# A change to a kernel

A Trainium2 kernel in raw Bass. Each change is traced through the code before it is run; then its result is given, and at the end why.

## The inputs

From the reference program:

~~~python
kernel_name = 'mk_macaron_d1_jaxref_r4_7e7b45'
_drawn_inputs = setup_inputs
def setup_inputs(seed: int=0):
    np.random.seed(seed)
    _w = jnp.asarray
    def _L0_attn_setup():
        import jax, jax.numpy as jnp
        import numpy as np
        DT = 0.01
        DAMP_MIN = 0.0005
        BATCH, SEQ, D_IN, N_STATE = (16, 512, 256, 128)
        key = jax.random.key(seed)
        k1, k2, k3, k4, k5 = jax.random.split(key, 5)
        u = jax.random.normal(k1, (BATCH, SEQ, D_IN), jnp.float32)
        A_real = jnp.minimum(jax.random.normal(k2, (N_STATE,), jnp.float32) * 0.1 - DAMP_MIN, -DAMP_MIN)
        A_imag = jax.random.normal(k3, (N_STATE,), jnp.float32)
        B = jax.random.normal(k4, (N_STATE, D_IN), jnp.float32) * 0.02
        C = jax.random.normal(k5, (D_IN, N_STATE), jnp.float32) * 0.02
        return {'u': u, 'A_real': A_real, 'A_imag': A_imag, 'B': B, 'C': C}
    _L0_attn_in = _L0_attn_setup()
    def _L0_ffn_setup():
        import jax, jax.numpy as jnp
        import numpy as np
        B, S, D, E, F = (2, 512, 256, 8, 1024)
        key = jax.random.key(seed)
        ks = jax.random.split(key, 4)
        return {'hidden_states': jax.random.normal(ks[0], (B, S, D), dtype=jnp.float32), 'Wr': jax.random.normal(ks[1], (D, E), dtype=jnp.float32) * (1.0 / np.sqrt(D)), 'W1': jax.random.normal(ks[2], (E, D, F), dtype=jnp.float32) * (1.0 / np.sqrt(D)), 'b1': jnp.zeros((E, F), dtype=jnp.float32), 'W2': jax.random.normal(ks[3], (E, F, D), dtype=jnp.float32) * (1.0 / np.sqrt(F)), 'b2': jnp.zeros((E, D), dtype=jnp.float32)}
    _L0_ffn_in = _L0_ffn_setup()
    _d = {'L0_attn_u': _L0_attn_in['u'], 'L0_attn_A_real': _L0_attn_in['A_real'], 'L0_attn_A_imag': _L0_attn_in['A_imag'], 'L0_attn_B': _L0_attn_in['B'], 'L0_attn_C': _L0_attn_in['C'], 'L0_ffn_Wr': _L0_ffn_in['Wr'], 'L0_ffn_W1': _L0_ffn_in['W1'], 'L0_ffn_b1': _L0_ffn_in['b1'], 'L0_ffn_W2': _L0_ffn_in['W2'], 'L0_ffn_b2': _L0_ffn_in['b2']}
    _x0 = _d['L0_attn_u']
    _d['L0_attn_u'] = jax.random.normal(jax.random.fold_in(jax.random.key(seed), 1), (1, 4096, 256), dtype=_x0.dtype)
    del _x0
    return _d
def setup_inputs(seed=0):
    import zlib
    import numpy as np
    out = dict(_drawn_inputs(seed))
    spreads = {'L0_ffn_b1': (0.0, 0.279), 'L0_ffn_b2': (0.0, 0.1)}
    factors = {}
    for name, (base, spread) in spreads.items():
        noise = np.random.default_rng([zlib.crc32(name.encode()), seed]).standard_normal(out[name].shape)
        drawn = base * np.exp(spread * noise) if base else spread * noise
        out[name] = jnp.asarray(drawn.astype(out[name].dtype))
    for name, factor in factors.items():
        out[name] = (out[name] * factor).astype(out[name].dtype)
    return out
~~~

## The kernel

This version passes the check below. Parts that the changes do not touch are left out, as marked.

~~~python
# ... lines 1 to 3 stand in the diff
F32 = mybir.dt.float32
F16 = mybir.dt.float16
BF16 = mybir.dt.bfloat16
I32 = mybir.dt.int32
U32 = mybir.dt.uint32
U8 = mybir.dt.uint8
ALU = mybir.AluOpType
ACT = mybir.ActivationFunctionType
AX = mybir.AxisListType.X
ABSMAX = bass.bass_isa.ReduceOp.absmax
P = 128
T = 4096
D = 256
DC = D // P
E = 8
F = 1024
FC = F // P
N = 128
NJ = T // P
CH = 512
CT = CH // P
NC = T // CH
NT = NJ + E - 1
NTE = NT + NT % 2
PAIRS = 2
RW = D + 2
NB = E + 1
GR = 8
RING = 6
EPS = 1e-5
DT = 0.01
BIG = 8192.0
# ... lines 36 to 43 left out
NW = 2 * E
class Chain:
    def __init__(self, engine, sem):
        self.engine, self.sem, self.n = engine, sem, 0
    def link(self, instruction):
        instruction.then_inc(self.sem, 1)
        self.n += 1
        self.engine.wait_ge(self.sem, self.n)
def macaron(nc, A):
# ... lines 53 to 55 left out
    x2_dram = nc.dram_tensor("x_after_ssm", [T, D], F32, kind="Internal").ap()
    ctx = ExitStack()
    with ctx:
        def sb(name, shape, dt=F32):
            return ctx.enter_context(nc.sbuf_tensor(name, shape, dt))
        def sem(name):
            return ctx.enter_context(nc.semaphore(name))
        ARENA = 15872
        big = sb("weights_arena", [P, 2 * E * WB + 4 * ARENA], U8)
        iota_r = sb("iota_r", [P, P])
        part = sb("part", [P, 1])
        part_i = sb("part_i", [P, 1], I32)
        iota_i = sb("iota_i", [P, P], I32)
        ident = sb("ident", [P, P])
        earlier = sb("earlier", [P, P], BF16)
        ones = sb("ones", [P, P], BF16)
        one = sb("one", [P, 1])
        rev = sb("rev", [P, E])
        iota_h = sb("iota_h", [P, P], F16)
        token_h = sb("token_h", [P, NJ, PAIRS], F16)
        token_i = sb("token_i", [P, NJ], I32)
        mhalf = sb("mhalf", [P, NJ])
        wr = sb("wr", [P, DC, E])
        wrc = sb("wrc", [P, DC, NB])
        bt = sb("bt", [P, DC, N])
        ct = sb("ct", [P, D + NB])
        b1t = sb("b1t", [P, E * FC])
        ev = sb("ev", [P, 24])
        turn = sb("turn", [P, 2, CH])
        back = sb("back", [P, 2, CH])
        rho = sb("rho", [P, 1])
        state = sb("state", [P, 2])
# ... lines 88 to 98 left out
        logits = sb("logits", [P, NJ, E])
        records = sb("records", [P, NJ, 4])
        shift, rstd, halfp = (records[:, :, k] for k in range(3))
        nmean = sb("nmean", [P, NJ])
        m2 = sb("m2", [P, NJ])
        sorti = sb("sorti", [P, NT, 3], I32)
        eid = sb("eid", [P, NT], I32)
        def view(at, *shape, dt=F32):
            size = 1
            for s in shape:
                size *= s
            words = size // 2 if dt in (F16, BF16) else size
            assert at + words <= ARENA
            a = big[:, 2 * E * WB + 4 * at:2 * E * WB + 4 * (at + words)].bitcast(dt)
            names = "abcd"[:len(shape)]
            if len(shape) == 1:
                return a
            return a.rearrange("p (" + " ".join(names) + ") -> p " + " ".join(names),
                               **{n: s for n, s in zip(names, shape)})
        xall = view(0, NC, CT, D)
        xt = [view(8192 + k * DC * CH, DC, CH) for k in range(2)]
        xstat = view(10240, NJ, 6)
        xmv = view(10432, NJ, 2)
        xve = view(10496, NJ)
# ... lines 123 to 135 stand in the diff
        og = [view(6144 + k * RW, RW) for k in range(2)]
        xg = [view(8192 + k * D, D) for k in range(RING)]
        xng = [view(9728 + k * D, D) for k in range(2)]
        xts = [view(10240 + k * 256, 2, DC, P, dt=F16) for k in range(2)]
        xs = view(0, NJ, RW)
        uns = [view(NJ * RW + k * CT * D, CT, D) for k in range(2)]
        uts = [view(NJ * RW + 2 * CT * D + k * DC * CH, DC, CH) for k in range(2)]
        zz = view(NJ * RW + 2 * CT * D + 2 * DC * CH, 2, CH)
        zb = view(NJ * RW + 2 * CT * D + 2 * DC * CH + 2 * CH, 2, CH)
# ... lines 145 to 150 stand in the diff
        rs = sb("rs", [P, NJ])
        nb = sb("nb", [P, NJ])
        sd = sb("sd", [P, NJ])
        lpart = sb("lpart", [P, CT, E])
        junk = sb("junk", [P, D], BF16)
        banks = ctx.enter_context(nc.psum_tensor("banks", [P, 8 * 512], F32))
        bank = [banks[:, 512 * k:512 * (k + 1)] for k in range(8)]
        dumps = [iota_i[:].bitcast(BF16), junk[:], bank[3][:, 0:D], bank[3][:, D:2 * D]]
        ybanks = banks[:, 4 * 512:8 * 512].rearrange("p (i w) -> p i w", i=CT)
        par_in = sem("par_in")
        xload = [sem(f"xload{c}") for c in range(NC)]
        wload = [sem(f"wload{t}") for t in range(NW)]
        iota_done = sem("iota_done")
        const_done = sem("const_done")
        par_t = sem("par_t")
        par_sb = sem("par_sb")
        dve_chain = sem("dve_chain")
        pool_chain = sem("pool_chain")
        rho_in = sem("rho_in")
        rho_out = sem("rho_out")
        ext_t = sem("ext_t")
        a_stats = sem("a_stats")
        a_nb = sem("a_nb")
        a_t = sem("a_t")
        a_xt = sem("a_xt")
        a_lg = sem("a_lg")
        a_ve = sem("a_ve")
        w_sum = sem("w_sum")
        w_sc = sem("w_sc")
# ... lines 180 to 185 stand in the diff
        inv_done = sem("inv_done")
        S = {}
        for ph in (1, 2):
            S[ph] = {k: sem(f"{k}_{ph}") for k in (
                "diff exps top onehot counts rec_ready rec_stored vals row rowused sorted_sb sorted_all b2in xn turned "
                "xt_hi xt m1 gelu h_hi hsplit m2 o_chain o").split()}
# ... lines 192 to 199 stand in the diff
        x1_chunks = x1_dram.rearrange("(n i p) d -> n p i d", p=P, i=CT)
        x2_chunks = x2_dram.rearrange("(n i p) d -> n p i d", p=P, i=CT)
        def in_slot(k):
            return len(range(k, NT, RING))
# ... lines 204 to 211 left out
            a = big[:, (2 * e + which + LAG) * WB:(2 * e + which + LAG + 1) * WB].bitcast(F32)
            return a if which == 0 else a.rearrange("p (f d) -> p f d", f=FC)
        braw = view(14336, D)
        craw = view(14592, DC, N)
# ... lines 216 to 222 stand in the diff
            def load_x(c):
                sp.dma_start(xall[:, c], u_chunks[c]).then_inc(xload[c], 16)
            load_x(0)
            sp.dma_start(wr[:], A["L0_ffn_Wr"].rearrange("(c p) e -> p c e", p=P)).then_inc(par_in, 16)
            sp.dma_start(araw[:, 0:1], A["L0_attn_A_real"].unsqueeze(1)).then_inc(par_in, 16)
            sp.dma_start(araw[:, 1:2], A["L0_attn_A_imag"].unsqueeze(1)).then_inc(par_in, 16)
            sp.dma_start(braw, A["L0_attn_B"]).then_inc(par_in, 16)
            sp.dma_start(craw, A["L0_attn_C"].rearrange("(c p) n -> p c n", p=P)).then_inc(par_in, 16)
            sp.dma_start(b1raw, A["L0_ffn_b1"].rearrange("e (c p) -> (e c) p", p=P)).then_inc(par_in, 16)
            for c in (1, 2):
                load_x(c)
            for e in range(E):
                for c in {1: (3, 4, 5), 2: (6, 7)}.get(e, ()):
                    load_x(c)
                if e >= E - 2:
                    sp.wait_ge(a_t, (e - E + 3) * NC // 2)
                    sp.wait_ge(a_stats, (e - E + 3) * NC // 2)
                for which, W in enumerate((W1, W2)):
                    at = (2 * e + which + LAG) * WB
# ... lines 242 to 252 stand in the diff
                sp.wait_ge(S[ph]["rec_ready"], 1)
                sp.dma_start(rec_dram[ph].rearrange("(p j) k -> p j k", p=P), records[:]).then_inc(S[ph]["rec_stored"], 16)
            store_records(1)
            load_b2(1)
            for k in range(RING):
                sp.wait_ge(S[1]["scat"][k], 16 * in_slot(k))
            for c in range(NC):
# ... lines 260 to 268 stand in the diff
        def _(pool):
            chain = Chain(pool, pool_chain)
            pool.iota(iota_i[:], [[1, P]], base=0, channel_multiplier=0).then_inc(iota_done, 1)
            pool.iota(part_i[:], [[0, 1]], base=0, channel_multiplier=1).then_inc(iota_done, 1)
            pool.memset(mhalf[:], -0.5).then_inc(iota_done, 1)
            pool.wait_ge(iota_done, 3)
            pool.iota(token_i[:], [[P, NJ]], base=-(T // 2), channel_multiplier=1).then_inc(iota_done, 1)
            pool.wait_ge(rho_in, 1)
            pool.tensor_tensor(ev[:, 13:14], ev[:, 12:13], mhalf[:, 0:1], ALU.pow).then_inc(rho_out, 1)
            pool.wait_ge(a_ve, 1)
            chain.link(pool.tensor_tensor(rstd, xve, mhalf[:], ALU.pow))
            pool.tensor_tensor(shift, xneg, rstd, ALU.mult).then_inc(a_nb, 1)
            def ffn(ph, src, dst):
                s = S[ph]
# ... lines 283 to 289 stand in the diff
                        pool.wait_ge(s["o"], q - RING + 1)
                    for to, source, index in ((xg[k], table, 0), (recf[:, k, :], rec_dram[ph], 1)):
                        if index == 1 and q == 0:
                            pool.wait_ge(s["sorted_all"], 1)
                            pool.wait_ge(s["rec_stored"], 16)
                        pool.indirect_dma_start(to, None, source, bass.IndirectOffsetOnAxis(
# ... lines 296 to 302 left out
                    fetch(q)
                for q in range(NT):
                    scatter(q)
# ... lines 306 to 324 stand in the diff
            def turned_x(c):
                act.wait_ge(a_t, c + 1)
                if c >= 2:
                    act.wait_ge(a_lg, c - 1)
                for d in range(DC):
                    last = act.copy(xt[c % 2][:, d, :], bank[2 * (c % 2) + d][:])
                last.then_inc(a_xt, 1)
            def row_sums(e, which):
                act.wait_ge(wload[2 * e + which], 16)
                src = raw(e, which)
                to = dump if which == 0 else dump.rearrange("p (f d) -> p f d", f=FC)
# ... lines 336 to 338 left out
                act.activation(to, src, ACT.Abs, accum_out=wsum[:, n:n + 1]).then_inc(w_sum, 1)
            def high_part(e, which):
                hi, lo = weight_parts(e, which)
                n = 2 * e + which
                act.wait_ge(w_sc, e + 1)
                if e >= 2:
                    act.wait_ge(w_lo, n - LAG + 1)
# ... lines 346 to 352 stand in the diff
            turned_x(2)
            row_sums(0, 1)
            turned_x(3)
# ... lines 356 to 372 left out
                high_part(e, 1)
                if e == 3:
                    odds(1)
# ... lines 376 to 382 stand in the diff
                        act.wait_ge(s["turned"], q - 1)
                    act.wait_ge(s["gath"][q % RING], q // RING * 32 + 32)
                    act.activation(xng[q % 2], xg[q % RING], ACT.Identity, bias=recf[:, q % RING, 0:1],
                                   scale=recf[:, q % RING, 1:2]).then_inc(s["xn"], 1)
                experts = {}
                def high_x(q):
                    e = experts[q] = act.value_load(eid[0:1, q:q + 1], min_val=0, max_val=E - 1)
                    act.wait_ge(s["turned"], q + 1)
                    if q >= 2:
                        act.wait_ge(s["xt"], q - 1)
                        act.wait_ge(s["m1"], q * 2 - 2)
# ... lines 394 to 403 stand in the diff
                        act.wait_ge(s["m1"], q * 2 + half + 1)
                        if half == 0 and q >= 2:
                            act.wait_ge(s["hsplit"], q * 2 - 2)
                        for f in range(half * 4, half * 4 + 4):
                            src = bank[2 * (q % 2) + half][:, (f % 4) * P:(f % 4 + 1) * P]
                            last = act.activation(hb[q % 2][:, f, :], src, ACT.Gelu,
                                                  bias=b1t[:, bass.ds(e * FC + f, 1)], scale=inv1[:, bass.ds(e, 1)])
                        last.then_inc(s["gelu"], 1)
                    if q + 2 < NT:
                        high_x(q + 2)
                    if q + 3 < NT:
                        norm(q + 3)
# ... lines 416 to 422 stand in the diff
                    j = c * CT + i
                    act.activation(uns[c % 2][:, i, :], xs[:, j, 0:D], ACT.Identity, bias=nb[:, j:j + 1],
                                   scale=rs[:, j:j + 1]).then_inc(s_un, 1)
# ... lines 426 to 432 stand in the diff
            def squares(c):
                act.wait_ge(s_x2, c + 1)
                act.wait_ge(s_nm, c + 1)
                if c >= 1:
                    act.wait_ge(s_sq, c)
                for i in range(CT):
                    j = c * CT + i
                    last = act.activation(dumps[i], xs[:, j, 0:D], ACT.Square, bias=nmean[:, j:j + 1],
                                          accum_out=m2[:, j:j + 1])
                last.then_inc(s_sq, 1)
# ... lines 443 to 447 left out
            for c in range(NC):
                if c + 2 < NC:
                    turned(c + 2)
                if c + 3 < NC:
# ... lines 452 to 454 left out
            squares(NC - 1)
# ... lines 456 to 458 left out
        def _(dve):
            chain = Chain(dve, dve_chain)
            link = chain.link
# ... lines 462 to 472 stand in the diff
            link(dve.memset(records[:, :, 3], 0.0))
            dve.tensor_copy(token_h[:, 0:NJ // 2, :], nmean[:, 0:NJ // 2].unsqueeze(2).to_broadcast([P, NJ // 2, PAIRS]))
            dve.tensor_scalar(token_h[:, NJ // 2:NJ, :],
                              nmean[:, NJ // 2:NJ].unsqueeze(2).to_broadcast([P, NJ // 2, PAIRS]), 1.0, None, ALU.add)
            dve.memset(wrc[:, :, E], 1.0 / D)
            def entry_stats(c):
                dve.wait_ge(xload[c], 16)
                for i in range(CT):
                    last = dve.bn_stats(xstat[:, c * CT + i, :], xall[:, c, i, :])
# ... lines 482 to 486 left out
            def weight_scales(e):
# ... lines 488 to 492 left out
                dve.reciprocal(wscale[:, two], wmag[:, two]).then_inc(w_sc, 1)
# ... lines 494 to 501 left out
            for c in range(DC):
                dve.scalar_tensor_tensor(wrc[:, c, 0:E], bank[5][:, E * FC:E * FC + E], -1.0 / D, wr[:, c, :], ALU.mult,
                                         ALU.add).then_inc(par_sb, 1)
# ... lines 505 to 508 left out
            dve.tensor_copy(ct[:, 0:D], bank[4][:, DC * N:DC * N + D]).then_inc(par_sb, 1)
# ... lines 510 to 528 left out
            dve.scalar_tensor_tensor(col(12), col(11), col(11), col(16), ALU.mult, ALU.add).then_inc(rho_in, 1)
# ... lines 530 to 551 left out
            def product_scales():
                of = lambda t, k: t[:, 0:NW].rearrange("p (e k) -> p k e", k=2)[:, k, :]
# ... lines 554 to 565 left out
            ej = lambda a: a.rearrange("p (e j) -> p e j", e=E)
            swap = lambda a: a.rearrange("p (e j) -> p j e", e=E)
            over_e = lambda a: a.unsqueeze(2).to_broadcast([P, NJ, E])
            top = rt[5][:, 0:NJ]
            first = rt[5][:, NJ:2 * NJ]
            pos = rt[5][:, 2 * NJ:3 * NJ]
            tile = rt[5][:, 3 * NJ:4 * NJ]
            small = lambda k: rt[5][:, 5 * NJ + 8 * k:5 * NJ + 8 * k + 8]
            cnt, tiles, tend, base = small(0), small(1), small(2), small(3)
            onehot = rt[3][:, 0:E * NJ // 2].bitcast(BF16)
            def route_choose(ph):
                s = S[ph]
                link(dve.tensor_reduce(top, logits[:], AX, ALU.max))
                link(dve.tensor_tensor(je(rt[2]), logits[:], over_e(top), ALU.is_equal))
                link(dve.tensor_tensor(je(rt[2]), je(rt[2]), rev[:].unsqueeze(1).to_broadcast([P, NJ, E]), ALU.mult))
                link(dve.tensor_reduce(first, je(rt[2]), AX, ALU.max))
                dve.tensor_tensor(je(onehot), rev[:].unsqueeze(1).to_broadcast([P, NJ, E]), over_e(first),
                                  ALU.is_equal).then_inc(s["onehot"], 1)
                dve.tensor_tensor(je(rt[0]), logits[:], over_e(top), ALU.subtract).then_inc(s["top"], 1)
# ... lines 585 to 620 stand in the diff
                                  token_h[:].unsqueeze(2).to_broadcast([P, NJ, NTE // PAIRS, PAIRS]), ALU.mult) \
                    .then_inc(S[ph]["vals"], 1)
            def route_rows(ph, g):
                of = slice(GR * g, GR * g + GR)
                dve.tensor_tensor(
                    onerow[:, of, :].rearrange("p j (k t) -> p j k t", t=PAIRS),
                    iota_h[:].rearrange("p (k t) -> p k t", t=PAIRS).unsqueeze(1).to_broadcast([P, GR, P // PAIRS, PAIRS]),
                    place_h[:, 0, of, :].unsqueeze(2).to_broadcast([P, GR, P // PAIRS, PAIRS]), ALU.is_equal) \
# ... lines 629 to 645 stand in the diff
                number = bank[1][:, 0:NT]
                upper, empty, token, high = (view(12928 + NTE * k, NT) for k in range(4))
                dve.tensor_scalar(empty, number, 0.0, BIG, ALU.is_equal, ALU.mult)
                link(dve.tensor_scalar(upper, number, 0.0, None, ALU.is_gt))
                link(dve.tensor_tensor(token, number, upper, ALU.subtract))
                link(dve.scalar_tensor_tensor(token, token, float(T // 2), empty, ALU.add, ALU.add))
                dve.tensor_scalar(sorti[:, :, 0], token, float(T - 1), None, ALU.min).then_inc(s["sorted_sb"], 1)
                dve.wait_ge(s["sorted_sb"], 1)
                dve.tensor_scalar(sorti[:, :, 1], sorti[:, :, 0], P - 1, 5, ALU.bitwise_and, ALU.arith_shift_left)
                dve.tensor_copy(sorti[:, :, 2], token)
                link(dve.tensor_scalar(high.bitcast(I32), sorti[:, :, 0], 7, None, ALU.arith_shift_right))
# ... lines 657 to 663 stand in the diff
                    src = bank[6 + q % 2][:, 0:DC * P].rearrange("p (c t) -> p c t", c=DC)
                    sc = xscale[:, bass.ds(e, 1)]
                    dve.wait_ge(s["xt_hi"], q + 1)
                    dve.scalar_tensor_tensor(xts[q % 2][:, 1], src, sc, xts[q % 2][:, 0], ALU.mult, ALU.subtract) \
                        .then_inc(s["xt"], 1)
                def split_h(q):
                    sc = hscale[:, bass.ds(experts[q], 1)]
                    if q >= 2:
                        dve.wait_ge(s["m2"], q - 1)
                    for half in range(2):
# ... lines 674 to 678 left out
                        dve.scalar_tensor_tensor(hs[q % 2][:, 1, f, :], hb[q % 2][:, f, :], sc,
                                                 hs[q % 2][:, 0, f, :], ALU.mult, ALU.subtract).then_inc(s["hsplit"], 1)
                def result(q):
# ... lines 682 to 684 left out
                    dve.wait_ge(s["m2"], q + 1)
# ... lines 686 to 724 left out
            dve.tensor_scalar(xve, xmv[:, :, 1], EPS, None, ALU.add).then_inc(a_ve, 1)
# ... lines 726 to 728 left out
            dve.wait_ge(a_lg, NC)
# ... lines 730 to 749 left out
            route_owners(1)
# ... lines 751 to 756 left out
            bounds_up()
            low_part(7, 0)
            product_scales()
# ... lines 760 to 781 stand in the diff
                    scan = dve.tensor_tensor_scan(zz[:, part_of, :], rho[:].to_broadcast([P, CH]), zz[:, part_of, :],
                                                  state[:, part_of:part_of + 1], ALU.mult, ALU.add)
                scan.then_inc(s_scan, 1)
                if c >= 1:
# ... lines 786 to 796 stand in the diff
                dve.tensor_tensor(hr[c % 2], zb[:, 0, :], zb[:, 1, :], ALU.add).then_inc(s_hr, 1)
            logits_of(NC - 1)
            dve.wait_ge(s_lg, NC)
# ... lines 800 to 816 stand in the diff
                pe.transpose(bank[4][:, DC * N + c * P:DC * N + (c + 1) * P], craw[:, c, :], ident[:])
            pe.transpose(bank[5][:, 0:E * FC], b1raw, ident[0:E * FC, 0:E * FC])
            for c in range(DC):
                last = pe.matmul(bank[5][:, E * FC:E * FC + E], onesf, wr[:, c, :], start=(c == 0), stop=(c == DC - 1))
            last.then_inc(par_t, 1)
            def turn_rows(src, to, done):
                for d in range(DC):
# ... lines 824 to 832 stand in the diff
                    pe.wait_ge(a_xt, c - 1)
                turn_rows(xall[:, c], bank[2 * (c % 2):2 * (c % 2) + 2], a_t)
            entry_turn(0)
            for c in range(NC):
                if c + 1 < NC:
                    entry_turn(c + 1)
                if c == 0:
                    pe.wait_ge(par_sb, DC)
                    for d in range(DC):
                        last = pe.matmul(bank[7][:, 0:NB], craw[:, d, :], wrc[:, d, :], start=(d == 0), stop=(d == DC - 1))
# ... lines 843 to 850 left out
            def largest_bounds():
                pe.wait_ge(g_in, 1)
                pe.transpose(bank[7][0:NW + E, 0:P], bound[:], ident[:]).then_inc(g_t, 1)
                pe.wait_ge(g_max, 1)
                pe.matmul(bank[7][:, 256:256 + NW + E], gbc[0:NW + E, :], ident[0:NW + E, 0:NW + E], start=True,
                          stop=True).then_inc(g_all, 1)
            def route(ph):
                s = S[ph]
                onehot = rt[3][:, 0:E * NJ // 2].bitcast(BF16)
                pe.wait_ge(s["onehot"], 1)
                if ph == 1:
                    pe.wait_ge(par_sb, 1 + DC)
                by_expert = onehot.rearrange("p (j e) -> p e j", e=E)
                counted = [bank[0][:, 256 * k:256 * k + 256].rearrange("p (e j) -> p e j", e=E) for k in range(2)]
# ... lines 865 to 871 stand in the diff
                    for j in range(GR * g, GR * g + GR):
# ... lines 873 to 880 stand in the diff
                    pe.wait_ge(s["xn"], q + 1)
                    if q >= 2:
                        pe.wait_ge(s["xt"], q - 1)
                    for d in range(DC):
                        last = pe.transpose(bank[6 + q % 2][:, d * P:(d + 1) * P], xng[q % 2][:, d * P:(d + 1) * P],
                                            ident[:])
                    last.then_inc(s["turned"], 1)
                def weights_of(q):
                    return pe.snap(pe.value_load(eid[0:1, q:q + 1], min_val=0, max_val=E - 1) * (2 * WB))
# ... lines 890 to 908 left out
                def product2(q, w):
# ... lines 910 to 922 left out
                    last.then_inc(s["m2"], 1)
# ... lines 924 to 941 left out
            def turn_chunk(c):
                if c >= 1:
                    pe.wait_ge(s_uts, c)
                for i in range(CT):
                    pe.wait_ge(s_un, c * CT + i + 1)
                    for d in range(DC):
                        last = pe.transpose(bank[d][:, i * P:(i + 1) * P], uns[c % 2][:, i, d * P:(d + 1) * P], ident[:])
                last.then_inc(s_ut, 1)
            def into_states(c):
                pe.wait_ge(s_uts, c + 1)
                if c >= 1:
                    pe.wait_ge(s_mod, c)
                for d in range(DC):
# ... lines 955 to 972 stand in the diff
            for c in range(NC):
                if c + 1 < NC:
                    into_states(c + 1)
# ... lines 976 to 982 stand in the diff
          "L0_ffn_b2").split()
def kernel(**inputs):
    import concourse.bacc as bacc
    import numpy as np
    from concourse.bass_utils import run_bass_kernel_spmd
# ... lines 988 to 993 left out
~~~

## The check

Each version is built for the chip and then run in the instruction-level simulator with its race detector on. The run must end, and the outputs must be finite and agree with the reference within bounds. A version can fail by a data race, a semaphore race, a deadlock, NaN or inf, wrong values, a read of memory that it has not written, or a refusal by the build. The simulator fills memory that was never written with NaN and refuses most reads of bytes that still belong to an earlier tile.

## Change 1, to the kernel above

~~~diff
--- before.py
+++ after.py
@@ -1,3 +1,4 @@
+import math
 from contextlib import ExitStack
 import concourse.bass as bass
 from concourse import mybir
@@ -123,13 +124,13 @@
         xneg = view(10528, NJ)
         gbc = view(12608, P)
         onesf = view(13120, P)
-        dump = view(13312, DC * F, dt=BF16)
+        dump = view(14848, DC * F, dt=BF16)
         q1 = view(8320, NJ, NTE, dt=F16)
         sval = view(8960, NJ, NTE, dt=F16)
         place_i = view(9600, 2, NJ, dt=I32)
         place_h = view(9664, 2, NJ, PAIRS, dt=F16)
         onerow = view(10240, NJ, P, dt=F16)
-        rt = [view(14336 + 256 * k, E * NJ) for k in range(6)]
+        rt = [view(13312 + 256 * k, E * NJ) for k in range(6)]
         hb = [view(k * 1024, FC, P) for k in range(2)]
         b2b = view(2048, E * D)
         hs = [view(4096 + k * 1024, 2, FC, P, dt=F16) for k in range(2)]
@@ -145,6 +146,7 @@
         hr = [view(NJ * RW + 2 * CT * D + 2 * DC * CH + 4 * CH + k * CH, CH) for k in range(2)]
         aa = view(11264, 2, CH)
         spare = sb("spare", [P, 1])
+        ln2 = sb("ln2", [P, 1])
         recf = sb("recf", [P, RING, 4])
         stats = sb("stats", [P, 2, 6])
         var1 = sb("var1", [P, NJ])
@@ -180,6 +182,7 @@
         w_hi = sem("w_hi")
         w_lo = sem("w_lo")
         g_in = sem("g_in")
+        owners = sem("owners")
         g_t = sem("g_t")
         g_max = sem("g_max")
         g_all = sem("g_all")
@@ -192,8 +195,9 @@
             S[ph]["gath"] = [sem(f"gath{k}_{ph}") for k in range(RING)]
             S[ph]["scat"] = [sem(f"scat{k}_{ph}") for k in range(RING)]
         s_load = [sem(f"s_load{k}") for k in range(NC)]
-        s_store, s_nb, s_un, s_ut, s_uts, s_g, s_mod, s_hr, s_y, s_lg, s_nm, s_x2, s_sq, s_nb2, s_scan = (
-            sem(n) for n in ("s_store s_nb s_un s_ut s_uts s_g s_mod s_hr s_y s_lg s_nm s_x2 s_sq s_nb2 s_scan").split())
+        s_nb, s_un, s_ut, s_uts, s_g, s_mod, s_hr, s_y, s_lg, s_nm, s_x2, s_sq, s_nb2, s_scan, s_neg, s_lx, s_prod, s_state, s_ext = (
+            sem(n) for n in ("s_nb s_un s_ut s_uts s_g s_mod s_hr s_y s_lg s_nm s_x2 s_sq s_nb2 s_scan s_neg s_lx s_prod s_state s_ext").split())
+        s_stored = [sem(f"s_stored{k}") for k in range(2)]
         W1 = A["L0_ffn_W1"].rearrange("e (c p) f -> e p c f", p=P)
         W2 = A["L0_ffn_W2"].rearrange("e (c p) d -> e p c d", p=P)
         u_chunks = u.rearrange("(n i p) d -> n p i d", p=P, i=CT)
@@ -216,7 +220,7 @@
         b1raw = view(14848, P)[0:E * FC]
         araw = sb("araw", [P, 2])
         NPAR = 6
-        BATCHES = ((0, 1), (1, 3), (3, NC))
+        BATCHES = ((0, 1), (1, 3), (3, 5), (5, NC))
         block = ctx.enter_context(nc.Block())
         @block.sync
         def _(sp):
@@ -242,11 +246,12 @@
                     sp.dma_start(big[:, at:at + WB].bitcast(F32).rearrange("p (c f) -> p c f", c=W.shape[2]), W[e]) \
                         .then_inc(wload[2 * e + which], 16)
             def load_b2(ph):
-                sp.wait_ge(S[ph]["sorted_sb"], 1)
                 if ph == 1:
+                    sp.wait_ge(S[ph]["sorted_sb"], 1)
                     sp.wait_ge(w_lo, 2 * (E - 2) + 2)
                 else:
-                    sp.wait_ge(s_store, 16 * NC)
+                    sp.wait_ge(s_stored[0], 16 * (NC // 2))
+                    sp.wait_ge(s_sq, NC // 2)
                 sp.dma_start(b2b, A["L0_ffn_b2"].rearrange("e d -> (e d)").partition_broadcast(P)) \
                     .then_inc(S[ph]["b2in"], 16)
             def store_records(ph):
@@ -260,9 +265,10 @@
                 sp.dma_start(xs[:, c * CT:(c + 1) * CT, :], x1_chunks[c]).then_inc(s_load[c], 16)
             for c in range(NC):
                 sp.wait_ge(s_x2, c + 1)
-                sp.dma_start(x2_chunks[c], xs[:, c * CT:(c + 1) * CT, 0:D]).then_inc(s_store, 16)
+                sp.dma_start(x2_chunks[c], xs[:, c * CT:(c + 1) * CT, 0:D]).then_inc(s_stored[2 * c // NC], 16)
+                if c == NC - 2:
+                    load_b2(2)
             store_records(2)
-            load_b2(2)
             for k in range(RING):
                 sp.wait_ge(S[2]["scat"][k], 16 * in_slot(k))
         @block.gpsimd
@@ -283,7 +289,8 @@
                 table = src
                 pool.wait_ge(s["sorted_sb"], 1)
                 if ph == 2:
-                    pool.wait_ge(s_store, 16 * NC)
+                    for k in range(2):
+                        pool.wait_ge(s_stored[k], 16 * (NC // 2))
                 def fetch(q):
                     k = q % RING
                     if q >= RING:
@@ -306,19 +313,39 @@
                     if q + RING < NT:
                         fetch(q + RING)
             ffn(1, u, x1_dram)
-            for first, last in BATCHES:
+            def inverse_deviations(k):
+                first, last = BATCHES[k]
                 for c in range(first, last):
                     pool.wait_ge(s_load[c], 16)
                 of = slice(first * CT, last * CT)
-                pool.tensor_scalar(nb[:, of], xs[:, of, D], -1.0, None, ALU.mult)
                 chain.link(pool.tensor_scalar(var1[:, of], xs[:, of, D + 1], EPS, None, ALU.add))
                 chain.link(pool.tensor_tensor(rs[:, of], var1[:, of], mhalf[:, of], ALU.pow))
-                chain.link(pool.tensor_tensor(sd[:, of], rs[:, of], var1[:, of], ALU.mult))
+                pool.wait_ge(s_neg, k + 1)
                 pool.tensor_tensor(nb[:, of], nb[:, of], rs[:, of], ALU.mult).then_inc(s_nb, 1)
+                pool.tensor_tensor(sd[:, of], rs[:, of], var1[:, of], ALU.mult).then_inc(s_nb, 1)
+            def second_norm(of):
+                chain.link(pool.tensor_scalar(m2[:, of], m2[:, of], 1.0 / D, EPS, ALU.mult, ALU.add))
+                chain.link(pool.tensor_tensor(rstd[:, of], m2[:, of], mhalf[:, of], ALU.pow))
+                pool.tensor_tensor(shift[:, of], nmean[:, of], rstd[:, of], ALU.mult).then_inc(s_nb2, 1)
+            zr, zi = zz[:, 0, CH - 1:CH], zz[:, 1, CH - 1:CH]
+            cl, sl = turn[:, 0, CH - 1:CH], turn[:, 1, CH - 1:CH]
+            for k in range(len(BATCHES) - 1):
+                inverse_deviations(k)
+            for c in range(NC - 1):
+                pool.wait_ge(s_scan, c + 1)
+                pool.tensor_tensor(ev[:, 18:19], zr, cl, ALU.mult)
+                pool.tensor_tensor(ev[:, 19:20], zi, cl, ALU.mult)
+                pool.tensor_tensor(ev[:, 20:21], zi, sl, ALU.mult)
+                pool.tensor_tensor(ev[:, 21:22], zr, sl, ALU.mult).then_inc(s_prod, 1)
+                pool.wait_ge(s_prod, c + 1)
+                pool.tensor_tensor(state[:, 0:1], ev[:, 18:19], ev[:, 20:21], ALU.add)
+                pool.tensor_tensor(state[:, 1:2], ev[:, 19:20], ev[:, 21:22], ALU.subtract).then_inc(s_state, 1)
+                if c == 0:
+                    inverse_deviations(len(BATCHES) - 1)
+            pool.wait_ge(s_sq, NC - 1)
+            second_norm(slice(0, NJ - CT))
             pool.wait_ge(s_sq, NC)
-            chain.link(pool.tensor_scalar(m2[:], m2[:], 1.0 / D, EPS, ALU.mult, ALU.add))
-            chain.link(pool.tensor_tensor(rstd, m2[:], mhalf[:], ALU.pow))
-            pool.tensor_tensor(shift, nmean[:], rstd, ALU.mult).then_inc(s_nb2, 1)
+            second_norm(slice(NJ - CT, NJ))
             ffn(2, x2_dram, out)
         @block.scalar
         def _(act):
@@ -346,7 +373,7 @@
                 act.activation(hi, raw(e, which), ACT.Copy, scale=wscale[:, n:n + 1]).then_inc(w_hi, 1)
             def odds(ph):
                 act.wait_ge(S[ph]["diff"], 1)
-                act.activation(rt[1], rt[0], ACT.Exp).then_inc(S[ph]["exps"], 1)
+                act.activation(rt[1], rt[0], ACT.Exp, bias=ln2[:, 0:1]).then_inc(S[ph]["exps"], 1)
             turned_x(0)
             turned_x(1)
             row_sums(0, 0)
@@ -376,7 +403,7 @@
             def ffn(ph):
                 s = S[ph]
                 act.activation(spare[:], mhalf[:, 0:1], ACT.Gelu)
-                act.wait_ge(s["sorted_sb"], 1)
+                act.wait_ge(owners, ph)
                 act.wait_ge(inv_done, 1)
                 def norm(q):
                     if q >= 2:
@@ -394,10 +421,10 @@
                     src = bank[6 + q % 2][:, 0:DC * P].rearrange("p (c t) -> p c t", c=DC)
                     act.activation(xts[q % 2][:, 0], src, ACT.Copy, scale=xscale[:, bass.ds(e, 1)]).then_inc(s["xt_hi"], 1)
                 norm(0)
+                high_x(0)
                 norm(1)
-                high_x(0)
+                high_x(1)
                 norm(2)
-                high_x(1)
                 for q in range(NT):
                     e = experts[q]
                     for half in range(2):
@@ -416,7 +443,7 @@
             ffn(1)
             act.activation(spare[:], mhalf[:, 0:1], ACT.Exp)
             def normalise(c):
-                act.wait_ge(s_nb, 1 + sum(first <= c for first, last in BATCHES[1:]))
+                act.wait_ge(s_nb, 1 + 2 * sum(first <= c for first, last in BATCHES[1:]))
                 if c >= 2:
                     act.wait_ge(s_ut, c - 1)
                 for i in range(CT):
@@ -426,7 +453,7 @@
             def turned(c):
                 act.wait_ge(s_ut, c + 1)
                 if c >= 2:
-                    act.wait_ge(s_lg, c - 1)
+                    act.wait_ge(s_lx, c - 1)
                 for d in range(DC):
                     last = act.copy(uts[c % 2][:, d, :], bank[d])
                 last.then_inc(s_uts, 1)
@@ -462,11 +489,14 @@
             dve.wait_ge(iota_done, 4)
             dve.tensor_copy(iota_r[:], iota_i[:])
             link(dve.tensor_copy(part[:], part_i[:]))
-            dve.memset(onesf, 1.0)
             dve.tensor_scalar(ident[:], iota_r[:], part[:], None, ALU.is_equal).then_inc(const_done, 1)
-            dve.tensor_scalar(earlier[:], iota_r[:], part[:], -1.0, ALU.is_gt, ALU.add)
+            dve.tensor_scalar(onesf, iota_r[:], part[:], -1.0, ALU.is_lt, ALU.mult)
+            link(dve.tensor_scalar(gbc, iota_r[:], part[:], BIG, ALU.is_equal, ALU.mult))
+            link(dve.tensor_tensor(earlier[:], onesf, gbc, ALU.add))
             dve.memset(ones[:], 1.0)
+            dve.memset(onesf, 1.0).then_inc(const_done, 1)
             dve.memset(one[:], 1.0)
+            dve.memset(ln2[:], math.log(2.0))
             dve.tensor_scalar(rev[:], iota_r[:, 0:E], -1.0, float(E), ALU.mult, ALU.add)
             dve.tensor_copy(iota_h[:], iota_r[:])
             dve.tensor_copy(nmean[:], token_i[:])
@@ -585,36 +615,30 @@
             def route_odds(ph):
                 s = S[ph]
                 dve.wait_ge(s["top"], 1)
-                dve.wait_ge(a_nb if ph == 1 else s_nb2, 1)
+                dve.wait_ge(a_nb if ph == 1 else s_nb2, ph)
                 dve.tensor_tensor(je(rt[0]), je(rt[0]), over_e(rstd), ALU.mult).then_inc(s["diff"], 1)
             def route_count(ph):
                 s = S[ph]
                 dve.wait_ge(s["counts"], 1)
-                link(dve.tensor_tensor_scan(rt[4], one[:].to_broadcast([P, E * NJ]), bank[0][:, 256:512], 0.0,
-                                            ALU.mult, ALU.add))
-                ends = ej(rt[4])[:, :, NJ - 1]
-                dve.tensor_tensor(rt[2], rt[4], bank[0][:, 0:256], ALU.add)
-                dve.tensor_tensor(cnt[:, 1:E], ends[:, 1:E], ends[:, 0:E - 1], ALU.subtract)
-                link(dve.tensor_copy(cnt[:, 0:1], ends[:, 0:1]))
+                total, before = (ej(bank[0][:, 256 * k:256 * k + 256]) for k in (1, 0))
+                link(dve.tensor_reduce(cnt, total, AX, ALU.add))
                 link(dve.tensor_scalar(tiles.bitcast(I32), cnt, float(P - 1), None, ALU.add))
                 link(dve.tensor_scalar(tend.bitcast(I32), tiles.bitcast(I32), 7, None, ALU.arith_shift_right))
-                link(dve.tensor_copy(tiles, tend.bitcast(I32)))
-                link(dve.tensor_tensor_scan(tend, one[:].to_broadcast([P, E]), tiles, 0.0, ALU.mult, ALU.add))
-                dve.tensor_tensor(cnt, ends, cnt, ALU.subtract)
-                link(dve.tensor_tensor(tiles, tend, tiles, ALU.subtract))
-                link(dve.scalar_tensor_tensor(base, tiles, float(P), cnt, ALU.mult, ALU.subtract))
-                link(dve.tensor_tensor(ej(rt[2]), ej(rt[2]), base.unsqueeze(2).to_broadcast([P, E, NJ]), ALU.add))
-                link(dve.tensor_tensor(ej(rt[2]), ej(rt[2]), onehot.rearrange("p (j e) -> p e j", e=E), ALU.mult))
-                link(dve.tensor_reduce(pos, swap(rt[2]), AX, ALU.add))
+                link(dve.scalar_tensor_tensor(base, tend.bitcast(I32), float(P), cnt, ALU.mult, ALU.subtract))
+                link(dve.tensor_tensor(total[:, 1:E, 0], total[:, 1:E, 0], base[:, 0:E - 1], ALU.add))
+                link(dve.tensor_tensor_scan(rt[4], one[:].to_broadcast([P, E * NJ]), bank[0][:, 256:512], -1.0,
+                                            ALU.mult, ALU.add))
+                link(dve.tensor_tensor(rt[2], rt[4], bank[0][:, 0:256], ALU.add))
+                with nc.allow_low_precision(reason="whole numbers under 2 ** 24, exact as int32"):
+                    link(dve.tensor_reduce(tile.bitcast(I32), swap(rt[2]), AX, ALU.max))
             def route_tiles(ph):
                 posi = tile.bitcast(I32)
-                link(dve.tensor_copy(posi, pos))
                 dve.tensor_scalar(place_i[:, 0], posi, P - 1, None, ALU.bitwise_and)
                 link(dve.tensor_scalar(place_i[:, 1], posi, 7, None, ALU.arith_shift_right))
                 link(dve.tensor_copy(place_h, place_i.unsqueeze(3).to_broadcast([P, 2, NJ, PAIRS])))
                 pairs = lambda a: a.rearrange("p j (k t) -> p j k t", t=PAIRS)
                 link(dve.tensor_tensor(
-                    pairs(q1), iota_h[:, 0:NTE].rearrange("p (k t) -> p k t", t=PAIRS).unsqueeze(1)
+                    pairs(q1), iota_h[:, int(BIG) // P:int(BIG) // P + NTE].rearrange("p (k t) -> p k t", t=PAIRS).unsqueeze(1)
                     .to_broadcast([P, NJ, NTE // PAIRS, PAIRS]),
                     place_h[:, 1].unsqueeze(2).to_broadcast([P, NJ, NTE // PAIRS, PAIRS]), ALU.is_equal))
                 dve.tensor_tensor(pairs(sval), pairs(q1),
@@ -629,17 +653,18 @@
                     .then_inc(S[ph]["row"], 1)
             def route_owners(ph):
                 ntc = view(12288, NT, E)
+                link(dve.tensor_copy(tiles, tend.bitcast(I32)))
+                link(dve.tensor_tensor_scan(tend, one[:].to_broadcast([P, E]), tiles, 0.0, ALU.mult, ALU.add))
                 link(dve.tensor_tensor(ntc, iota_r[:, 0:NT].unsqueeze(2).to_broadcast([P, NT, E]),
                                        tend.unsqueeze(1).to_broadcast([P, NT, E]), ALU.is_ge))
                 eidf = view(12800, NT)
                 link(dve.tensor_reduce(eidf, ntc, AX, ALU.add))
-                dve.tensor_scalar(eid[:], eidf, float(E - 1), None, ALU.min)
+                dve.tensor_scalar(eid[:], eidf, float(E - 1), None, ALU.min).then_inc(owners, 1)
             def route_weigh(ph):
                 s = S[ph]
                 dve.wait_ge(s["exps"], 1)
                 link(dve.tensor_reduce(halfp, je(rt[1]), AX, ALU.add))
-                link(dve.reciprocal(halfp, halfp))
-                dve.tensor_scalar(halfp, halfp, 0.5, None, ALU.mult).then_inc(s["rec_ready"], 1)
+                dve.reciprocal(halfp, halfp).then_inc(s["rec_ready"], 1)
             def route_sorted(ph):
                 s = S[ph]
                 dve.wait_ge(s["rowused"], NJ // GR)
@@ -657,7 +682,7 @@
                 dve.tensor_tensor(sorti[:, :, 1], sorti[:, :, 1], high.bitcast(I32), ALU.add).then_inc(s["sorted_all"], 1)
             def ffn(ph):
                 s = S[ph]
-                dve.wait_ge(s["sorted_sb"], 1)
+                dve.wait_ge(owners, ph)
                 experts = {}
                 def split_x(q):
                     e = experts[q] = dve.value_load(eid[0:1, q:q + 1], min_val=0, max_val=E - 1)
@@ -760,22 +785,33 @@
             low_part(7, 1)
             ffn(1)
             both = lambda a: a.unsqueeze(1).to_broadcast([P, 2, CH])
-            cl, sl = turn[:, 0, CH - 1:CH], turn[:, 1, CH - 1:CH]
-            zr, zi = zz[:, 0, CH - 1:CH], zz[:, 1, CH - 1:CH]
             def logits_of(c):
+                of = slice(c * CT, (c + 1) * CT)
+                if c + 1 < NC:
+                    dve.wait_ge(s_y, c + 1)
+                    scores, from_x, mean = ybanks[:, :, D:D + E], ybanks[:, :, D + NB:D + NB + E], ybanks[:, :, D + E]
+                else:
+                    dve.wait_ge(s_ext, 1)
+                    ext, from_x = (bank[2][:, 64 * k:64 * k + 4 * w].rearrange("p (i e) -> p i e", e=w)
+                                   for k, w in ((0, NB), (1, E)))
+                    scores, mean = ext[:, :, 0:E], ext[:, :, E]
+                dve.scalar_tensor_tensor(nmean[:, of], mean, -1.0, xs[:, of, D], ALU.mult, ALU.subtract).then_inc(s_nm, 1)
+                dve.wait_ge(s_nb, 2 * sum(first <= c for first, last in BATCHES))
+                link(dve.tensor_tensor(lpart[:], from_x, sd[:, of].unsqueeze(2).to_broadcast([P, CT, E]), ALU.mult))
+                dve.tensor_tensor(logits[:, of, :], lpart[:], scores, ALU.add).then_inc(s_lg, 1)
+            def add_y(c):
                 dve.wait_ge(s_y, c + 1)
-                of = slice(c * CT, (c + 1) * CT)
-                dve.scalar_tensor_tensor(nmean[:, of], ybanks[:, :, D + E], -1.0, xs[:, of, D], ALU.mult, ALU.subtract) \
-                    .then_inc(s_nm, 1)
-                link(dve.tensor_tensor(lpart[:], ybanks[:, :, D + NB:D + NB + E],
-                                       sd[:, of].unsqueeze(2).to_broadcast([P, CT, E]), ALU.mult))
-                dve.tensor_tensor(logits[:, of, :], lpart[:], ybanks[:, :, D:D + E], ALU.add).then_inc(s_lg, 1)
-            def add_y(c):
                 rows = xs[:, c * CT:(c + 1) * CT, 0:D]
                 dve.tensor_tensor(rows, rows, ybanks[:, :, 0:D], ALU.add).then_inc(s_x2, 1)
-            dve.wait_ge(s_nb, len(BATCHES))
+            for begin, end in BATCHES:
+                for c in range(begin, end):
+                    dve.wait_ge(s_load[c], 16)
+                of = slice(begin * CT, end * CT)
+                dve.tensor_scalar(nb[:, of], xs[:, of, D], -1.0, None, ALU.mult).then_inc(s_neg, 1)
             for c in range(NC):
                 dve.wait_ge(s_g, c + 1)
+                if c >= 1:
+                    dve.wait_ge(s_state, c)
                 dve.tensor_tensor(zz, turn[:], both(bank[2]), ALU.mult).then_inc(s_mod, 1)
                 dve.wait_ge(s_mod, c + 1)
                 for part_of in range(2):
@@ -786,11 +822,6 @@
                     logits_of(c - 1)
                     add_y(c - 1)
                 dve.wait_ge(s_scan, c + 1)
-                if c + 1 < NC:
-                    dve.tensor_tensor(ev[:, 20:21], zi, sl, ALU.mult)
-                    link(dve.tensor_tensor(ev[:, 21:22], zr, sl, ALU.mult))
-                    dve.scalar_tensor_tensor(state[:, 0:1], zr, cl, ev[:, 20:21], ALU.mult, ALU.add)
-                    link(dve.scalar_tensor_tensor(state[:, 1:2], zi, cl, ev[:, 21:22], ALU.mult, ALU.subtract))
                 link(dve.tensor_tensor(zb, zz, back[:], ALU.mult))
                 if c >= 2:
                     dve.wait_ge(s_y, c - 1)
@@ -800,17 +831,17 @@
             route_choose(2)
             add_y(NC - 1)
             route_count(2)
+            route_odds(2)
             route_tiles(2)
             for g in range(NJ // GR):
                 route_rows(2, g)
-            route_odds(2)
-            route_owners(2)
             route_weigh(2)
             route_sorted(2)
+            route_owners(2)
             ffn(2)
         @block.tensor
         def _(pe):
-            pe.wait_ge(const_done, 1)
+            pe.wait_ge(const_done, 2)
             pe.wait_ge(par_in, 16 * NPAR)
             for c in range(DC):
                 pe.transpose(bank[4][:, c * N:(c + 1) * N], braw[:, c * P:(c + 1) * P], ident[:])
@@ -824,9 +855,9 @@
                     for i in range(CT):
                         last = pe.transpose(to[d][:, i * P:(i + 1) * P], src[:, i, d * P:(d + 1) * P], ident[:])
                 last.then_inc(done, 1)
-            def idle(times, width=P):
+            def idle(times, to, width=P):
                 for _ in range(times):
-                    pe.matmul(bank[2][:, 0:width], ident[:], turn[:, 0, 0:width], start=True, stop=True)
+                    pe.matmul(to[:, 0:width], ident[:], turn[:, 0, 0:width], start=True, stop=True)
             def entry_turn(c):
                 pe.wait_ge(xload[c], 16)
                 if c >= 2:
@@ -865,7 +896,7 @@
                 pe.matmul(counted[0], earlier[:], by_expert, start=True, stop=True)
                 pe.matmul(counted[1], ones[:], by_expert, start=True, stop=True).then_inc(s["counts"], 1)
                 if ph == 2:
-                    idle(16)
+                    idle(24, bank[2])
                 pe.wait_ge(s["vals"], 1)
                 for g in range(NJ // GR):
                     pe.wait_ge(s["row"], g + 1)
@@ -873,8 +904,8 @@
                         last = pe.matmul(bank[1][:, 0:NTE], onerow[:, j, :], sval[:, j, :], start=(j == 0), stop=(j == NJ - 1))
                     last.then_inc(s["rowused"], 1)
                 if ph == 2:
-                    idle(12)
-                pe.wait_ge(s["sorted_sb"], 1)
+                    idle(24, bank[2])
+                pe.wait_ge(owners, ph)
             def ffn(ph):
                 s = S[ph]
                 def turn_tile(q):
@@ -955,18 +986,32 @@
                     last = pe.matmul(bank[2], bt[:, d, :], uts[c % 2][:, d, :], start=(d == 0), stop=(d == DC - 1))
                 last.then_inc(s_g, 1)
             def out_of_states(c):
+                last_one = c + 1 == NC
+                if last_one:
+                    pe.wait_ge(s_mod, NC)
                 if c >= 1:
                     pe.wait_ge(s_lg, c)
                     pe.wait_ge(s_x2, c)
                 for i in range(CT):
+                    to = bank[2][:, 64 + i * E:64 + (i + 1) * E] if last_one else ybanks[:, i, D + NB:D + NB + E]
                     for d in range(DC):
-                        pe.matmul(ybanks[:, i, D + NB:D + NB + E], uts[c % 2][:, d, i * P:(i + 1) * P], wrc[:, d, 0:E],
-                                  start=(d == 0), stop=(d == DC - 1))
+                        last = pe.matmul(to, uts[c % 2][:, d, i * P:(i + 1) * P], wrc[:, d, 0:E],
+                                         start=(d == 0), stop=(d == DC - 1))
+                last.then_inc(s_lx, 1)
+                if c + 2 >= NC:
+                    idle(8 if c + 2 == NC else 16, bank[0])
                 pe.wait_ge(s_hr, c + 1)
+                if last_one:
+                    for i in range(CT):
+                        last = pe.matmul(bank[2][:, i * NB:(i + 1) * NB], hr[c % 2][:, i * P:(i + 1) * P], ct[:, D:D + NB],
+                                         start=True, stop=True)
+                    last.then_inc(s_ext, 1)
+                width = D if last_one else D + NB
                 for i in range(CT):
-                    last = pe.matmul(ybanks[:, i, 0:D + NB], hr[c % 2][:, i * P:(i + 1) * P], ct[:], start=True, stop=True)
+                    last = pe.matmul(ybanks[:, i, 0:width], hr[c % 2][:, i * P:(i + 1) * P], ct[:, 0:width], start=True,
+                                     stop=True)
                 last.then_inc(s_y, 1)
-            idle(10, CH)
+            idle(12, bank[2], CH)
             turn_chunk(0)
             into_states(0)
             turn_chunk(1)
@@ -976,7 +1021,6 @@
                 if c + 2 < NC:
                     turn_chunk(c + 2)
                 out_of_states(c)
-            idle(8)
             route(2)
             ffn(2)
 INPUTS = ("L0_attn_u L0_attn_A_real L0_attn_A_imag L0_attn_B L0_attn_C L0_ffn_Wr L0_ffn_W1 L0_ffn_b1 L0_ffn_W2 "
~~~

### Trace

1. The hunks in order.
 - `math` import.
 - `dump` moves to word 14848, `rt` to 13312.
 - New `ln2`; semaphores `owners`, `s_neg`, `s_lx`, `s_prod`, `s_state`, `s_ext`, `s_stored[2]`; `s_store` goes.
 - `BATCHES` becomes four.
 - `load_b2(2)` is issued after store 6 with new waits.
 - Pool: `inverse_deviations`, `second_norm`, and the state products in `ev[:, 18:22]`.
 - ACT: `ln2` bias, `owners` wait, `high_x`/`norm` order, `s_nb` count, `s_lx`.
 - DVE: `earlier`, `onesf`, `gbc`; new `route_count`; later tile scan; `logits_of`; negation of `nb`; phase 2 order.
 - PE: `const_done` 2, `idle` target, `bank[2]` for the last chunk's logits.

2. Arena, words. `dump` holds 2048 bf16 = 1024 words, 14848..15872, exactly `ARENA`. `rt` covers 13312..14848, so the two stay disjoint. `dump` now covers `b1raw` (14848..14976). Can `row_sums(0, 0)` overwrite it before PE transposes it? ACT first runs `turned_x(0)` and `turned_x(1)`, waiting for `a_t` 2. PE issues the `b1raw` transpose before any `entry_turn`, and the Trainium skill's TensorE page says matmuls complete in program order. Closed. `rt[4]` and `rt[5]` cover `braw` and `craw`; the printed routing writes follow `a_lg` `NC`, after those PE reads.

3. Phase 2 arena: `xs` 0..8256, `uns` to 10304, `uts` to 12352, `zz` to 13376, `zb` to 14400, `hr[0]` to 14912, `hr[1]` to 15424. From PE, `logits_of(7)` now waits only `s_ext`, so `route_choose(2)` can run while PE still reads `hr[7 % 2]` = `hr[1]` for y. Does `rt` touch it? It ends at 14848, below 14912. `hr[0]` was last read by `out_of_states(6)`, ended by `s_y` 7, which `logits_of(6)` awaited. `zb` was consumed by the `hr` sum; `s_hr` 8 leads to `s_ext`. `q1`, `sval` and `onerow` overlay `uns`/`uts`, but are written after `add_y(7)` waited `s_y` 8. Closed.

4. Constants. `onesf` is −1 where column < partition, `gbc` is 8192 on the diagonal, and `earlier` is their sum; the link on `gbc` comes after both writes on DVE. Then `onesf` becomes 1 with the second `const_done`, and PE waits 2. As `lhsT`, `earlier` gives, for row m, −count(k>m) + 8192·onehot[m]. All values are exact in bf16.

5. `route_count`. `cnt` sums totals; `tend` is ceil(cnt/128) as int32; `base` is expert padding. Adding `base[0:E-1]` to column 0 of experts 1..7 shifts each by the preceding padding. The scan starts at −1: prior + count(k<=m) − 1 + 8192 = slot + 8192. Non-chosen entries stay below 4096 + 8·127 = 5112, so `max` takes the chosen one. 8192 is 64·128: `& 127` is unchanged and `>> 7` is tile + 64, matched by `iota_h[:, 64:104]`, inside 128 columns. Values correct. The DVE write into `total` is fp32 and each instruction has one PSUM input. The int32 output of `max` is inside `allow_low_precision`.

6. `tend` remains int32 until `route_owners`. Does anything overwrite it? `small(2)` lies in `rt[5]`; `upper` and its neighbours lie at 12928..13088, `ntc` at 12288..12600, `eidf` at 12800. None touches it. Phase 2 gathers land in 8192..9728. Closed for printed lines; the phase 1 call order around `route_owners(1)` is left out.

7. ACT, PE and DVE `ffn` wait `owners` 1 and 2, incremented after `eid`. If `owners` precedes `sorted_sb` in phase 1, can PE overwrite `bank[1]` early? m1 needs `xts`, then `turned`, `xn`, `gath`; Pool waits `sorted_sb` before fetching, and both reads of `number` precede that. Closed. `high_x(0)` before `norm(1)` needs only `turned` 1, which tile 0's `norm(0)` feeds. The PE calls of `turn_tile` are left out; tile 0 first closes it.

8. Pool normalisation. DVE negates after all `s_load`; Pool batch k waits `s_neg` k+1. Each batch gives `s_nb` +2, `nb` first. ACT at chunk 0 wants 1, at chunk 5 wants 7; DVE at chunk 0 wants 2, at chunk 7 wants 8. Can the two Pool increments swap? Each Q7 core works its instructions in order, and an instruction is complete only when all eight are, so the first cannot finish later. Batch 3 follows state 0, which needs only scan 0. No cycle.

9. State. At c=0 Pool waits `s_scan` 1, writes `ev` 18..21, waits `s_prod` 1, writes `state`, increments `s_state`. DVE iteration 1 waits `s_state` 1 before overwriting `zz`; iteration 7 waits 7. The next `ev` write waits the next scan, hence `s_state`. The self-wait on `s_prod` orders the four `ev` products before the `state` instructions read them. Formula: zr·cl + zi·sl and zi·cl − zr·sl, as removed. Closed.

10. Last chunk, `bank[2]`. PE waits `s_mod` 8, so DVE has read the states. Row logits go to columns 64..96, ext to 0..36; each group finishes before another `start` clears bits, and clearing leaves data. DVE reads after `s_ext`; PE next writes `bank[2]` in `route(2)` after `onehot`, which follows those reads. `idle` into `bank[0]` at c=6 comes after `into_states(7)` waited `s_uts` 8, so ACT has finished that bank. Squares use only `bank[3]` of PSUM. Closed.

11. `s_lx` c−1 at `turned(c)`: `uts[c % 2]` was last read by chunk c−2's logits matmuls, which increment it; `into_states(c-2)` is earlier on PE. Closed.

12. `b2b` 2048..4096 overlays chunks 1..3 (1032 words each, to 4128). `s_stored[0]` gets chunks 0..3; 64 means all landed. `s_sq` 4 covers ACT, and through `s_x2` 4 the DVE reads, through `s_nb` Pool's. It precedes store 7, which needs no b2. Pool's phase 2 waits both halves at 64. Closed.

13. `second_norm`: after `s_sq` 7 it uses columns 0..28, after 8 the rest; ACT's accumulations 28..32 are disjoint. DVE waits `s_nb2` 2 in `route_odds(2)`, after `add_y(7)`, so `squares(7)` can run. exp(x+ln 2) doubles the sum, so the reciprocal is 0.5/S; `ln2` is written before `diff` on DVE.

14. Space: `ln2` adds 4 bytes per partition before padding. The total cannot be formed, since lines 88 to 98 are left out. Semaphores visible come to about 152 of the 256 on the core, of which some are reserved.

15. Nothing printed fails. The riskiest access is `route_choose(2)` writing `rt` while PE reads `hr[1]`, closed by `13312 + 256 * k` ending at 14848. What remains open is hidden scratch use of `rt` and builder acceptance of the int32 operand in `scalar_tensor_tensor`. The forecast is a pass.

Verdict before the run: it passes the check (chance of passing: 83 in 100).

### Result

The version passed the check. It also gave the right result on a Trainium2 chip.

## Why change 1 passed

A near version failed with a data race:

~~~text
RaceCondition: Single-core race (core 0)
WRITE(weights_arena) without proper synchronization with prior op READ(weights_arena) which is PE instruction #3272, but this WRITE is only synchronized with PE instructions through #3271.
Prior Instruction I-19502 :  PE Matmult out=[dt.float32@banks_set+2048:[[4096, 128], [1, 256]]] in=[dt.float32@ct_set:[[265, 128], [1, 256]], dt.float32@weights_arena_set+47680:[[48640, 128], [1, 128]]] start_tensor_calc=True stop_tensor_calc=True tile_size=(128, 128) tile_position=(0, 0) 
[cut]
~~~

From that version to this one:

~~~diff
--- before.py
+++ after.py
@@ -125,5 +125,5 @@
         gbc = view(12608, P)
         onesf = view(13120, P)
-        dump = view(13312, DC * F, dt=BF16)
+        dump = view(14848, DC * F, dt=BF16)
         q1 = view(8320, NJ, NTE, dt=F16)
         sval = view(8960, NJ, NTE, dt=F16)
@@ -131,5 +131,5 @@
         place_h = view(9664, 2, NJ, PAIRS, dt=F16)
         onerow = view(10240, NJ, P, dt=F16)
-        rt = [view(14336 + 256 * k, E * NJ) for k in range(6)]
+        rt = [view(13312 + 256 * k, E * NJ) for k in range(6)]
         hb = [view(k * 1024, FC, P) for k in range(2)]
         b2b = view(2048, E * D)
~~~

The easiest place to break is the last chunk. From PE, `logits_of(NC - 1)` now waits only `dve.wait_ge(s_ext, 1)`, so `route_choose(2)` can write `rt` while PE still reads `hr[1]` for y. In the kernel before the change `rt` had the same unsafe base, but `logits_of` ran `dve.wait_ge(s_y, c + 1)` for the last chunk too, so those reads had ended.

In the passing version `rt = [view(13312 + 256 * k, E * NJ) ...]` ends at word 14848. `hr[1]` holds 14912..15424.

The near version had 14336, so `rt` reached 15872. Its message names a PE read at word 47680 of a 48640-word row. The arena starts at 48640 − 15872 = 32768, so the read is arena word 14912, the start of `hr[1]`. The output at word 2048 is bank 4 and 256 wide, so this is the first y matmul of the last chunk. Synchronisation reaching only #3271 fits the preceding `s_ext` matmul. The message as printed, up to the cut, does not name the writer. Likely it is the `is_equal` into `rt[2]`, which then held 14848..15104.

The deciding rule comes from the message and the code: a wait on `s_ext` does not cover a PE matmul issued after the increment.

The trace in hindsight. The forecast was right. Step 3 decided it: it asked whether `rt` touches `hr[1]` once only `s_ext` is awaited from PE, and "It ends at 14848, below 14912" is the true separation. Recounted: 13312 + 6·256 = 14848, and `hr[1]` starts at 14912.

Two steps carry a slip that does not touch the verdict. Step 7 speaks of "both reads of `number`", but there are three, for `empty`, `upper` and `token`; all three still come before `sorted_sb`. It also puts the PE wait on `owners` in `ffn`, while the code has it at the end of `route(ph)`. Step 8 says that DVE negates after all `s_load`, but each batch is negated after the loads of its own chunks and of the batches before it, which covers all that the batch needs.

Steps 6 and 7 rested partly on left-out phase 1 order and PE calls, and step 14 on an unformed space total. The pass settles the two doubts of step 15: the build accepted the int32 operand in `scalar_tensor_tensor`, and no hidden use of `rt` gave a reported race or a wrong result. The separate chip run also gave the right result.

To carry over. When a consumer's wait is moved from the last matmul to an earlier one, list the buffers that the later matmuls still read and compare their word ranges with every scratch view the released engine writes next.
